# A change to a kernel

A Trainium2 kernel in raw Bass. Each change is traced through the code before it is run; then its result is given, and at the end why.

## The inputs

From the reference program:

~~~python
kernel_name = 'mk_dlrm_tower_d1_rec_r8_3b22b2'
~~~

The reference program's inputs, by name, type and shape:

~~~text
dense_ctx: float32 [2048, 16]
ids: int32 [2048, 27]
tbl_0: float32 [1000, 128]
tbl_1: float32 [12500, 128]
tbl_2: float32 [1250, 128]
tbl_3: float32 [125000, 128]
tbl_4: float32 [12500, 128]
tbl_5: float32 [1000, 128]
tbl_6: float32 [1000, 128]
tbl_7: float32 [12500, 128]
tbl_8: float32 [1250, 128]
tbl_9: float32 [12500, 128]
tbl_10: float32 [1250, 128]
tbl_11: float32 [12500, 128]
tbl_12: float32 [12500, 128]
tbl_13: float32 [12500, 128]
tbl_14: float32 [1250, 128]
tbl_15: float32 [1000, 128]
tbl_16: float32 [12500, 128]
tbl_17: float32 [12500, 128]
tbl_18: float32 [1000, 128]
tbl_19: float32 [1000, 128]
tbl_20: float32 [1000, 128]
tbl_21: float32 [1000, 128]
tbl_22: float32 [1000, 128]
tbl_23: float32 [1000, 128]
tbl_24: float32 [1000, 128]
tbl_25: float32 [1000, 128]
tbl_26: float32 [1000, 128]
W_top1: float32 [3823, 512]
b_top1: float32 [512]
W_top2: float32 [512, 256]
b_top2: float32 [256]
W_top3: float32 [256, 1]
~~~

## The kernel

This version passes the check below.

~~~python
import concourse.bass as bass
from concourse import mybir
from contextlib import ExitStack
def dlrm_tower_kernel(nc, dense_ctx, ids, tables, w_top1, b_top1, w_top2, b_top2, w_top3, out):
    fp32 = mybir.dt.float32
    fp32r = mybir.dt.float32r
    i32 = mybir.dt.int32
    ALU = mybir.AluOpType
    ACT = mybir.ActivationFunctionType
    P = 128
    BATCH, NF = ids.shape
    D = tables[0].shape[1]
    NCTX = dense_ctx.shape[1]
    K1, H1 = w_top1.shape
    H2 = w_top2.shape[1]
    TILES = BATCH // P
    NPAIR = NF * (NF - 1) // 2
    NCOL = NPAIR + NCTX + 1
    assert D == P and K1 == NF * D + NCOL - 1 and H1 == 512 and BATCH % P == 0
    GF = 4
    GROUPS = [list(range(f, min(f + GF, NF))) for f in range(0, NF, GF)]
    NG = len(GROUPS)
    COL_CHUNKS = [(c, min(P, NCOL - c)) for c in range(0, NCOL, P)]
    NCC = len(COL_CHUNKS)
    FULL = NCOL // P
    REST = NCOL - FULL * P
    W1_CHUNKS = NF + NCC
    K2 = H1 // P
    PER = H1 // H2
    W_CHUNKS = W1_CHUNKS + K2 // PER
    STAGES = 6
    Q = 32
    NJ = P // Q
    GE = NF + 1
    XW = 2 * GE
    QB = 2
    UNIT = 2 * QB
    UNITS = Q // UNIT
    ctx = ExitStack()
    with ctx:
        def sb(name, shape, dt=fp32):
            return ctx.enter_context(nc.sbuf_tensor(name, shape, dt))
        def ps(name, shape):
            return ctx.enter_context(nc.psum_tensor(name, shape, fp32))
        def sem(name):
            return ctx.enter_context(nc.semaphore(name))
        w_hi = sb("w_hi", [P, W_CHUNKS, H1], fp32r)
        w_lo = sb("w_lo", [P, W_CHUNKS, H1], fp32r)
        emb_x = sb("emb_x", [P, 2, P, Q], fp32r)
        emb = sb("emb", [P, NF * D])
        g_buf = sb("g_buf", [P, 2 * Q * XW])
        gram = sb("gram", [P, NF, NF])
        cols = sb("cols", [P, NCOL])
        ctx_rows = sb("ctx_rows", [P, TILES, NCTX])
        cols_hi = sb("cols_hi", [P, NCC * P], fp32r)
        cols_lo = sb("cols_lo", [P, NCC * P], fp32r)
        h1 = sb("h1", [P, H1])
        h1_hi = sb("h1_hi", [P, H1], fp32r)
        h1_lo = sb("h1_lo", [P, H1], fp32r)
        h2 = sb("h2", [P, H2])
        b2_rows = sb("b2_rows", [P, H2])
        w3_rows = sb("w3_rows", [P, H2])
        ident = sb("ident", [P, P])
        idx = sb("idx", [P, TILES, NF], i32)
        y = sb("y", [P, TILES])
        g_raw = g_buf[:, 0:Q * XW].rearrange("p (q n) -> p q n", n=XW)
        g_turned = g_buf[:, Q * XW:2 * Q * XW].rearrange("p (n f) -> p n f", f=Q)
        stage = g_buf[:, 0:STAGES * H1].rearrange("p (s n) -> p s n", s=STAGES)
        ps_t = ps("ps_t", [P, 2, GF * P])
        ps_acc = ps("ps_acc", [P, 2, H1])
        ps_gram = ps("ps_gram", [P, 2, 512])
        ps_late = ps("ps_late", [P, 512])
        ps_h2 = ps("ps_h2", [P, 512])
        s_ids = sem("s_ids")
        s_ctx = sem("s_ctx")
        s_const = sem("s_const")
        s_w_raw = [sem(f"s_w_raw{s}") for s in range(STAGES)]
        s_gather = [sem(f"s_gather{g}") for g in range(NG)]
        s_zero = sem("s_zero")
        s_ident = sem("s_ident")
        s_pads = sem("s_pads")
        s_ones = sem("s_ones")
        s_w_hi = sem("s_w_hi")
        s_w_lo = sem("s_w_lo")
        s_pe_t = sem("s_pe_t")
        s_emb_hi = sem("s_emb_hi")
        s_emb_lo = sem("s_emb_lo")
        s_emb_mm = sem("s_emb_mm")
        s_gram = sem("s_gram")
        s_act_raw = sem("s_act_raw")
        s_dve_raw = sem("s_dve_raw")
        s_turned = sem("s_turned")
        s_sum = sem("s_sum")
        s_cols = sem("s_cols")
        s_cols_t = sem("s_cols_t")
        s_cols_hi = sem("s_cols_hi")
        s_cols_lo = sem("s_cols_lo")
        s_acc = sem("s_acc")
        s_h1 = sem("s_h1")
        s_h1_t = sem("s_h1_t")
        s_h1_hi = sem("s_h1_hi")
        s_h1_lo = sem("s_h1_lo")
        s_l2 = sem("s_l2")
        s_h2 = sem("s_h2")
        s_y = sem("s_y")
        s_stored = sem("s_stored")
        def emb_part(part, f):
            return emb_x[:, part, :, f]
        def group_part(part, g):
            return emb_x[:, part, :, GROUPS[g][0]:GROUPS[g][-1] + 1]
        def turned_bank(n, g):
            return ps_t[:, n % 2, 0:GF * P].rearrange("p (b f) -> p b f", f=GF)[:, :, 0:len(GROUPS[g])]
        def gram_weights(q):
            return emb_x[:, 0, NJ * q:NJ * (q + 1), :].rearrange("p j f -> p (j f)")
        def gram_stream(q):
            return emb_x[:, :, NJ * q:NJ * (q + 1), 0:GE].rearrange("p x j f -> p j x f")
        def raw_blocks(j, k):
            rows = slice(j * Q, (j + 1) * Q)
            source = ps_gram[rows, :, 0:QB * NJ * XW].rearrange("p b (q n) -> p b q n", q=QB)
            target = g_raw[rows, k * UNIT:(k + 1) * UNIT, :].rearrange("p (b q) n -> p b q n", q=QB)
            return target, source[:, :, :, j * XW:(j + 1) * XW]
        block = ctx.enter_context(nc.Block())
        @block.sync
        def _(sp):
            def load_weights(c):
                s = c % STAGES
                if c >= STAGES:
                    sp.wait_ge(s_w_lo, c - STAGES + 1)
                if c < W1_CHUNKS:
                    rows = min(P, K1 - c * P)
                    sp.dma_start(stage[0:rows, s, :],
                                 w_top1[c * P:c * P + rows, :]).then_inc(s_w_raw[s], 16)
                    if rows < P:
                        sp.dma_start(stage[rows:rows + 1, s, :],
                                     b_top1.rearrange("(o n) -> o n", o=1)).then_inc(s_w_raw[s], 16)
                else:
                    k = (c - W1_CHUNKS) * PER
                    sp.dma_start(stage[:, s, :].rearrange("p (k n) -> p k n", k=PER),
                                 w_top2[k * P:(k + PER) * P, :].rearrange("(k p) n -> p k n", p=P)
                                 ).then_inc(s_w_raw[s], 16)
            sp.dma_start(idx[:, :, :].rearrange("p t f -> p (t f)"),
                         ids.rearrange("(p t) f -> p (t f)", t=TILES)).then_inc(s_ids, 16)
            for c in range(W_CHUNKS):
                load_weights(c)
            rows = dense_ctx.rearrange("(q j t) c -> j q (t c)", j=NJ, t=TILES)
            for j in range(NJ):
                sp.dma_start(ctx_rows[j * Q:(j + 1) * Q, :, :].rearrange("p t c -> p (t c)"),
                             rows[j, :, :]).then_inc(s_ctx, 16)
            sp.wait_ge(s_y, TILES)
            sp.dma_start(out.rearrange("(p t) o -> p (t o)", t=TILES),
                         y[:, :]).then_inc(s_stored, 16)
            sp.wait_ge(s_stored, 16)
        @block.gpsimd
        def _(pool):
            pool.memset(ident[:, :], 0.0).then_inc(s_zero, 1)
            pool.wait_ge(s_zero, 1)
            pool.affine_select(out=ident[:, :], in_=ident[:, :], compare_op=ALU.not_equal, fill=1.0,
                               base=0, pattern=[[-1, P]], channel_multiplier=1).then_inc(s_ident, 1)
            pool.wait_ge(s_ids, 16)
            for t in range(TILES):
                for g in range(NG):
                    if t > 0:
                        pool.wait_ge(s_pe_t, NG * (t - 1) + g + 1)
                    for f in GROUPS[g]:
                        pool.indirect_dma_start(
                            out=emb[:, f * D:(f + 1) * D], out_offset=None, in_=tables[f],
                            in_offset=bass.IndirectOffsetOnAxis(ap=idx[:, t, f:f + 1], axis=0)
                        ).then_inc(s_gather[g], 16)
        @block.tensor
        def _(pe):
            def turn_group(t, g):
                n = NG * t + g
                pe.wait_ge(s_gather[g], (t + 1) * 16 * len(GROUPS[g]))
                if n >= 2:
                    pe.wait_ge(s_emb_lo, n - 1)
                for i, f in enumerate(GROUPS[g]):
                    last = pe.transpose(turned_bank(n, g)[:, :, i], emb[:, f * D:(f + 1) * D],
                                        ident[:, :])
                last.then_inc(s_pe_t, 1)
            def split_product(acc, x_hi, x_lo, c, lo, hi, start, stop):
                rows = x_hi.shape[0]
                pe.matmul(acc, x_hi, w_hi[0:rows, c, lo:hi], start=start, stop=False)
                pe.matmul(acc, x_hi, w_lo[0:rows, c, lo:hi], start=False, stop=False)
                return pe.matmul(acc, x_lo, w_hi[0:rows, c, lo:hi], start=False, stop=stop)
            def multiply(t, f):
                g = f // GF
                if f == 0 and t >= 2:
                    pe.wait_ge(s_h1, t - 1)
                if f == GROUPS[g][0]:
                    pe.wait_ge(s_emb_lo, NG * t + g + 1)
                    if t == 0:
                        pe.wait_ge(s_w_lo, GROUPS[g][-1] + 1)
                last = split_product(ps_acc[:, t % 2, :], emb_part(0, f), emb_part(1, f), f, 0, H1,
                                     start=(f == 0), stop=False)
                if f == GROUPS[g][-1]:
                    last.then_inc(s_emb_mm, 1)
            def multiply_group(t, g):
                for f in GROUPS[g]:
                    multiply(t, f)
            def gram_unit(t, k):
                if k == 0:
                    pe.wait_ge(s_emb_lo, NG * t + NG)
                    if t == 0:
                        pe.wait_ge(s_pads, 1)
                if UNITS * t + k > 0:
                    pe.wait_ge(s_act_raw, UNITS * t + k)
                    pe.wait_ge(s_dve_raw, UNITS * t + k)
                for i in range(UNIT):
                    q = k * UNIT + i
                    last = pe.matmul(
                        ps_gram[:, i // QB, (i % QB) * NJ * XW:(i % QB + 1) * NJ * XW],
                        gram_weights(q), gram_stream(q), start=True, stop=True)
                last.then_inc(s_gram, 1)
            def turn_columns(t):
                pe.wait_ge(s_cols, t + 1)
                if t == 0:
                    pe.wait_ge(s_ones, 1)
                for n, (c, k) in enumerate(COL_CHUNKS):
                    turned = ps_late[0:k, n * P:(n + 1) * P].rearrange("p (q j) -> p j q", j=NJ)
                    last = pe.transpose(turned, cols[:, c:c + k], ident[:, :])
                last.then_inc(s_cols_t, 1)
            def multiply_columns(t):
                pe.wait_ge(s_cols_hi, t + 1)
                pe.wait_ge(s_cols_lo, t + 1)
                if t == 0:
                    pe.wait_ge(s_w_lo, W_CHUNKS)
                for n, (c, k) in enumerate(COL_CHUNKS):
                    last = split_product(ps_acc[:, t % 2, :], cols_hi[0:k, n * P:(n + 1) * P],
                                         cols_lo[0:k, n * P:(n + 1) * P], NF + n, 0, H1,
                                         start=False, stop=(n == NCC - 1))
                last.then_inc(s_acc, 1)
            def turn_h1(t):
                pe.wait_ge(s_h1, t + 1)
                for k in range(K2):
                    last = pe.transpose(ps_late[:, k * P:(k + 1) * P], h1[:, k * P:(k + 1) * P],
                                        ident[:, :])
                last.then_inc(s_h1_t, 1)
            def layer_2(t):
                pe.wait_ge(s_h1_hi, t + 1)
                pe.wait_ge(s_h1_lo, t + 1)
                if t > 0:
                    pe.wait_ge(s_h2, t)
                for k in range(K2):
                    last = split_product(ps_h2[:, 0:H2], h1_hi[:, k * P:(k + 1) * P],
                                         h1_lo[:, k * P:(k + 1) * P], W1_CHUNKS + k // PER,
                                         (k % PER) * H2, (k % PER + 1) * H2,
                                         start=(k == 0), stop=(k == K2 - 1))
                last.then_inc(s_l2, 1)
            BEFORE_UNIT = [2, 2, 1, 1, 1, 2, 1, 1]
            assert len(BEFORE_UNIT) == UNITS and sum(BEFORE_UNIT) == NF - 4 * GF
            pe.wait_ge(s_ident, 1)
            turn_group(0, 0)
            turn_group(0, 1)
            for t in range(TILES):
                multiply_group(t, 0)
                turn_group(t, 2)
                multiply_group(t, 1)
                turn_group(t, 3)
                multiply_group(t, 2)
                if t > 0:
                    turn_columns(t - 1)
                turn_group(t, 4)
                if t > 0:
                    multiply_columns(t - 1)
                multiply_group(t, 3)
                turn_group(t, 5)
                if t > 0:
                    turn_h1(t - 1)
                turn_group(t, 6)
                f = 4 * GF
                for k in range(UNITS):
                    for _ in range(BEFORE_UNIT[k]):
                        multiply(t, f)
                        f += 1
                    gram_unit(t, k)
                    if t + 1 < TILES and k in (4, 6):
                        turn_group(t + 1, (k - 4) // 2)
                if t > 0:
                    layer_2(t - 1)
            t = TILES - 1
            turn_columns(t)
            multiply_columns(t)
            turn_h1(t)
            layer_2(t)
        @block.scalar
        def _(act):
            def split_weights(c):
                rows = P if c != W1_CHUNKS - 1 else REST
                loads = c // STAGES + 1 + (c == W1_CHUNKS - 1)
                act.wait_ge(s_w_raw[c % STAGES], 16 * loads)
                act.activation(w_hi[0:rows, c, :], stage[0:rows, c % STAGES, :],
                               ACT.Copy).then_inc(s_w_hi, 1)
            def split_group(t, g):
                n = NG * t + g
                act.wait_ge(s_pe_t, n + 1)
                if t > 0:
                    act.wait_ge(s_emb_mm, n - NG + 1)
                    act.wait_ge(s_gram, UNITS * t)
                act.activation(group_part(0, g), turned_bank(n, g),
                               ACT.Copy).then_inc(s_emb_hi, 1)
            def split_columns(t):
                act.wait_ge(s_cols_t, t + 1)
                if t > 0:
                    act.wait_ge(s_acc, t)
                act.activation(cols_hi[:, 0:FULL * P], ps_late[:, 0:FULL * P], ACT.Copy)
                act.activation(cols_hi[0:REST, FULL * P:NCC * P], ps_late[0:REST, FULL * P:NCC * P],
                               ACT.Copy).then_inc(s_cols_hi, 1)
            def relu_h1(t):
                act.wait_ge(s_acc, t + 1)
                if t > 0:
                    act.wait_ge(s_h1_t, t)
                act.activation(h1[:, :], ps_acc[:, t % 2, :], ACT.Relu).then_inc(s_h1, 1)
            def split_h1(t):
                act.wait_ge(s_h1_t, t + 1)
                if t > 0:
                    act.wait_ge(s_l2, t)
                act.activation(h1_hi[:, :], ps_late[:, :], ACT.Copy).then_inc(s_h1_hi, 1)
            def take_blocks(t, k):
                act.wait_ge(s_gram, UNITS * t + k + 1)
                if k == 0:
                    if t == 0:
                        act.wait_ge(s_w_lo, W_CHUNKS)
                    else:
                        act.wait_ge(s_turned, t)
                for j in (0, 1):
                    target, source = raw_blocks(j, k)
                    last = act.activation(target, source, ACT.Copy)
                last.then_inc(s_act_raw, 1)
            act.dma_start(b2_rows[:, :], b_top2.partition_broadcast(P)).then_inc(s_const, 16)
            act.dma_start(w3_rows[:, :],
                          w_top3.rearrange("k o -> (k o)").partition_broadcast(P)
                          ).then_inc(s_const, 16)
            for t in range(TILES):
                for g in range(NG):
                    if t == 0:
                        for c in GROUPS[g]:
                            split_weights(c)
                    split_group(t, g)
                    if t > 0 and g == 3:
                        split_columns(t - 1)
                    if t > 0 and g == 4:
                        relu_h1(t - 1)
                    if t > 0 and g == 5:
                        split_h1(t - 1)
                if t == 0:
                    for c in range(NF, W_CHUNKS):
                        split_weights(c)
                for k in range(UNITS):
                    take_blocks(t, k)
            split_columns(TILES - 1)
            relu_h1(TILES - 1)
            split_h1(TILES - 1)
        @block.vector
        def _(dve):
            def split_weights(c):
                rows = P if c != W1_CHUNKS - 1 else REST
                dve.wait_ge(s_w_hi, c + 1)
                dve.tensor_tensor(w_lo[0:rows, c, :], stage[0:rows, c % STAGES, :],
                                  w_hi[0:rows, c, :].bitcast(fp32),
                                  ALU.subtract).then_inc(s_w_lo, 1)
            def split_group(t, g):
                n = NG * t + g
                dve.wait_ge(s_emb_hi, n + 1)
                dve.tensor_tensor(group_part(1, g), turned_bank(n, g),
                                  group_part(0, g).bitcast(fp32),
                                  ALU.subtract).then_inc(s_emb_lo, 1)
            def take_blocks(t, k):
                dve.wait_ge(s_gram, UNITS * t + k + 1)
                if t == 0 and k == 0:
                    dve.wait_ge(s_w_lo, W_CHUNKS)
                for j in (2, 3):
                    target, source = raw_blocks(j, k)
                    last = dve.tensor_copy(target, source)
                last.then_inc(s_dve_raw, 1)
            def turn_blocks(t):
                dve.wait_ge(s_act_raw, UNITS * (t + 1))
                dve.wait_ge(s_dve_raw, UNITS * (t + 1))
                dve.transpose(g_turned.rearrange("p n f -> p (n f)"),
                              g_raw.rearrange("p q n -> p n q")).then_inc(s_turned, 1)
            def add_parts(t):
                dve.wait_ge(s_turned, t + 1)
                dve.tensor_tensor(gram[:, :, :], g_turned[:, 0:NF, 0:NF],
                                  g_turned[:, GE:GE + NF, 0:NF], ALU.add).then_inc(s_sum, 1)
            def pack_pairs(t, f_from, f_to):
                if f_from == 0:
                    dve.wait_ge(s_sum, t + 1)
                    if t == 0:
                        dve.wait_ge(s_ctx, 16 * NJ)
                    else:
                        dve.wait_ge(s_cols_t, t)
                    dve.tensor_copy(cols[:, NPAIR:NPAIR + NCTX], ctx_rows[:, t, :])
                for f in range(f_from, f_to):
                    c = f * (NF - 1) - f * (f - 1) // 2
                    last = dve.tensor_tensor(cols[:, c:c + NF - 1 - f], gram[:, f + 1:NF, f],
                                             g_turned[:, GE + f, f + 1:NF], ALU.add)
                if f_to == NF - 1:
                    last.then_inc(s_cols, 1)
            def split_columns(t):
                dve.wait_ge(s_cols_hi, t + 1)
                dve.tensor_tensor(cols_lo[:, 0:FULL * P], ps_late[:, 0:FULL * P],
                                  cols_hi[:, 0:FULL * P].bitcast(fp32), ALU.subtract)
                rest = slice(FULL * P, NCC * P)
                dve.tensor_tensor(cols_lo[0:REST, rest], ps_late[0:REST, rest],
                                  cols_hi[0:REST, rest].bitcast(fp32),
                                  ALU.subtract).then_inc(s_cols_lo, 1)
            def split_h1(t):
                dve.wait_ge(s_h1_hi, t + 1)
                dve.tensor_tensor(h1_lo[:, :], ps_late[:, :], h1_hi[:, :].bitcast(fp32),
                                  ALU.subtract).then_inc(s_h1_lo, 1)
            def layer_3(t):
                if t == 0:
                    dve.wait_ge(s_const, 32)
                dve.wait_ge(s_l2, t + 1)
                dve.tensor_tensor(h2[:, :], ps_h2[:, 0:H2], b2_rows[:, :],
                                  ALU.add).then_inc(s_h2, 1)
                dve.wait_ge(s_h2, t + 1)
                dve.scalar_tensor_tensor(out=h2[:, :], in0=h2[:, :], scalar=0.0,
                                         in1=w3_rows[:, :], op0=ALU.max, op1=ALU.mult,
                                         accum_out=y[:, t:t + 1]).then_inc(s_y, 1)
            dve.memset(emb_x[:, :, :, NF:Q].bitcast(fp32), 0.0).then_inc(s_pads, 1)
            dve.memset(cols[:, NCOL - 1:NCOL], 1.0).then_inc(s_ones, 1)
            for t in range(TILES):
                for g in range(NG):
                    if t == 0:
                        for c in GROUPS[g]:
                            split_weights(c)
                    split_group(t, g)
                    if t > 0:
                        if g == 0:
                            turn_blocks(t - 1)
                        if g == 1:
                            add_parts(t - 1)
                            pack_pairs(t - 1, 0, 10)
                        if g == 2:
                            pack_pairs(t - 1, 10, NF - 1)
                            if t > 1:
                                layer_3(t - 2)
                        if g == 3:
                            split_columns(t - 1)
                        if g == 5:
                            split_h1(t - 1)
                if t == 0:
                    for c in range(NF, W_CHUNKS):
                        split_weights(c)
                for k in range(UNITS):
                    take_blocks(t, k)
            t = TILES - 1
            turn_blocks(t)
            add_parts(t)
            pack_pairs(t, 0, NF - 1)
            split_columns(t)
            layer_3(t - 1)
            split_h1(t)
            layer_3(t)
N_TABLES = 27
_INS = (["dense_ctx", "ids"] + [f"tbl_{i}" for i in range(N_TABLES)]
        + ["W_top1", "b_top1", "W_top2", "b_top2", "W_top3"])
def kernel(**inputs):
    import numpy as np
    import concourse.bacc as bacc
    from concourse.bass_utils import run_bass_kernel_spmd
    nc = bacc.Bacc("TRN2", target_bir_lowering=False, num_devices=1)
    arrays, aps = {}, {}
    for name in _INS:
        a = np.ascontiguousarray(inputs[name])
        arrays[f"in_{name}"] = a
        aps[name] = nc.dram_tensor(f"in_{name}", a.shape, mybir.dt.from_np(a.dtype),
                                   kind="ExternalInput").ap()
    batch = inputs["ids"].shape[0]
    out = nc.dram_tensor("out", (batch, 1), mybir.dt.float32, kind="ExternalOutput").ap()
    dlrm_tower_kernel(nc, aps["dense_ctx"], aps["ids"], [aps[f"tbl_{i}"] for i in range(N_TABLES)],
                      aps["W_top1"], aps["b_top1"], aps["W_top2"], aps["b_top2"], aps["W_top3"], out)
    r = run_bass_kernel_spmd(nc, [arrays], core_ids=[0])
    return r.results[0]["out"]
~~~

## The check

Each version is built for the chip and then run in the instruction-level simulator with its race detector on. The run must end, and the outputs must be finite and agree with the reference within bounds. A version can fail by a data race, a semaphore race, a deadlock, NaN or inf, wrong values, a read of memory that it has not written, or a refusal by the build. The simulator fills memory that was never written with NaN and refuses most reads of bytes that still belong to an earlier tile.

## Change 1, to the kernel above

~~~diff
--- before.py
+++ after.py
@@ -34,8 +34,8 @@
     GE = NF + 1
     XW = 2 * GE
     QB = 2
-    UNIT = 2 * QB
-    UNITS = Q // UNIT
+    UNITS = Q // QB
+    BANKS = 3
     ctx = ExitStack()
     with ctx:
         def sb(name, shape, dt=fp32):
@@ -68,9 +68,8 @@
         stage = g_buf[:, 0:STAGES * H1].rearrange("p (s n) -> p s n", s=STAGES)
         ps_t = ps("ps_t", [P, 2, GF * P])
         ps_acc = ps("ps_acc", [P, 2, H1])
-        ps_gram = ps("ps_gram", [P, 2, 512])
+        ps_gram = ps("ps_gram", [P, BANKS, 512])
         ps_late = ps("ps_late", [P, 512])
-        ps_h2 = ps("ps_h2", [P, 512])
         s_ids = sem("s_ids")
         s_ctx = sem("s_ctx")
         s_const = sem("s_const")
@@ -114,11 +113,11 @@
             return emb_x[:, 0, NJ * q:NJ * (q + 1), :].rearrange("p j f -> p (j f)")
         def gram_stream(q):
             return emb_x[:, :, NJ * q:NJ * (q + 1), 0:GE].rearrange("p x j f -> p j x f")
-        def raw_blocks(j, k):
+        def raw_blocks(t, j, k):
             rows = slice(j * Q, (j + 1) * Q)
-            source = ps_gram[rows, :, 0:QB * NJ * XW].rearrange("p b (q n) -> p b q n", q=QB)
-            target = g_raw[rows, k * UNIT:(k + 1) * UNIT, :].rearrange("p (b q) n -> p b q n", q=QB)
-            return target, source[:, :, :, j * XW:(j + 1) * XW]
+            bank = (UNITS * t + k) % BANKS
+            source = ps_gram[rows, bank, 0:QB * NJ * XW].rearrange("p (q n) -> p q n", q=QB)
+            return g_raw[rows, k * QB:(k + 1) * QB, :], source[:, :, j * XW:(j + 1) * XW]
         block = ctx.enter_context(nc.Block())
         @block.sync
         def _(sp):
@@ -202,17 +201,20 @@
                     pe.wait_ge(s_emb_lo, NG * t + NG)
                     if t == 0:
                         pe.wait_ge(s_pads, 1)
-                if UNITS * t + k > 0:
-                    pe.wait_ge(s_act_raw, UNITS * t + k)
-                    pe.wait_ge(s_dve_raw, UNITS * t + k)
-                for i in range(UNIT):
-                    q = k * UNIT + i
+                n = UNITS * t + k
+                if n >= BANKS:
+                    pe.wait_ge(s_act_raw, n - BANKS + 1)
+                    pe.wait_ge(s_dve_raw, n - BANKS + 1)
+                for i in range(QB):
+                    q = k * QB + i
                     last = pe.matmul(
-                        ps_gram[:, i // QB, (i % QB) * NJ * XW:(i % QB + 1) * NJ * XW],
+                        ps_gram[:, n % BANKS, i * NJ * XW:(i + 1) * NJ * XW],
                         gram_weights(q), gram_stream(q), start=True, stop=True)
                 last.then_inc(s_gram, 1)
             def turn_columns(t):
                 pe.wait_ge(s_cols, t + 1)
+                if t > 0:
+                    pe.wait_ge(s_h2, t)
                 if t == 0:
                     pe.wait_ge(s_ones, 1)
                 for n, (c, k) in enumerate(COL_CHUNKS):
@@ -238,15 +240,13 @@
             def layer_2(t):
                 pe.wait_ge(s_h1_hi, t + 1)
                 pe.wait_ge(s_h1_lo, t + 1)
-                if t > 0:
-                    pe.wait_ge(s_h2, t)
                 for k in range(K2):
-                    last = split_product(ps_h2[:, 0:H2], h1_hi[:, k * P:(k + 1) * P],
+                    last = split_product(ps_late[:, 0:H2], h1_hi[:, k * P:(k + 1) * P],
                                          h1_lo[:, k * P:(k + 1) * P], W1_CHUNKS + k // PER,
                                          (k % PER) * H2, (k % PER + 1) * H2,
                                          start=(k == 0), stop=(k == K2 - 1))
                 last.then_inc(s_l2, 1)
-            BEFORE_UNIT = [2, 2, 1, 1, 1, 2, 1, 1]
+            BEFORE_UNIT = [2, 1, 1, 0, 1, 1, 0, 1, 1, 0, 1, 1, 0, 1, 0, 0]
             assert len(BEFORE_UNIT) == UNITS and sum(BEFORE_UNIT) == NF - 4 * GF
             pe.wait_ge(s_ident, 1)
             turn_group(0, 0)
@@ -273,8 +273,8 @@
                         multiply(t, f)
                         f += 1
                     gram_unit(t, k)
-                    if t + 1 < TILES and k in (4, 6):
-                        turn_group(t + 1, (k - 4) // 2)
+                    if t + 1 < TILES and k in (8, 12):
+                        turn_group(t + 1, (k - 8) // 4)
                 if t > 0:
                     layer_2(t - 1)
             t = TILES - 1
@@ -323,7 +323,7 @@
                     else:
                         act.wait_ge(s_turned, t)
                 for j in (0, 1):
-                    target, source = raw_blocks(j, k)
+                    target, source = raw_blocks(t, j, k)
                     last = act.activation(target, source, ACT.Copy)
                 last.then_inc(s_act_raw, 1)
             act.dma_start(b2_rows[:, :], b_top2.partition_broadcast(P)).then_inc(s_const, 16)
@@ -369,7 +369,7 @@
                 if t == 0 and k == 0:
                     dve.wait_ge(s_w_lo, W_CHUNKS)
                 for j in (2, 3):
-                    target, source = raw_blocks(j, k)
+                    target, source = raw_blocks(t, j, k)
                     last = dve.tensor_copy(target, source)
                 last.then_inc(s_dve_raw, 1)
             def turn_blocks(t):
@@ -411,7 +411,7 @@
                 if t == 0:
                     dve.wait_ge(s_const, 32)
                 dve.wait_ge(s_l2, t + 1)
-                dve.tensor_tensor(h2[:, :], ps_h2[:, 0:H2], b2_rows[:, :],
+                dve.tensor_tensor(h2[:, :], ps_late[:, 0:H2], b2_rows[:, :],
                                   ALU.add).then_inc(s_h2, 1)
                 dve.wait_ge(s_h2, t + 1)
                 dve.scalar_tensor_tensor(out=h2[:, :], in0=h2[:, :], scalar=0.0,
@@ -447,9 +447,9 @@
             t = TILES - 1
             turn_blocks(t)
             add_parts(t)
+            layer_3(t - 1)
             pack_pairs(t, 0, NF - 1)
             split_columns(t)
-            layer_3(t - 1)
             split_h1(t)
             layer_3(t)
 N_TABLES = 27
~~~

### Trace

1. The diff, hunk by hunk.
   - Constants: `UNIT` is removed, `UNITS = Q // QB`, `BANKS = 3`.
   - PSUM: `ps_gram` goes from 2 banks to 3, and `ps_h2` is removed.
   - `raw_blocks(t, j, k)`: one bank and two q per unit.
   - `gram_unit`: bank `n % BANKS`, waits at `n - BANKS + 1`, two matmuls.
   - `turn_columns`: new wait on `s_h2 >= t`.
   - `layer_2`: output moves to `ps_late[:, 0:H2]`, and its `s_h2` wait goes.
   - `BEFORE_UNIT` has a new list, and the early `turn_group` calls are at k 8 and 12.
   - ACT and DVE `take_blocks` pass t.
   - `layer_3` reads `ps_late`.
   - Tail: `layer_3(t - 1)` moves before `pack_pairs`.

2. Constants. There are 27 tables, so NF = 27, GE = 28, XW = 56, NJ = 4, Q = 32, NG = 7 and UNITS = 16. The new list has 16 entries: 2+1+1+0+1+1+0+1+1+0+1+1+0+1+0+0 = 11 = 27 - 16, so both asserts hold. No printed use of `UNIT` or `ps_h2` survives.

3. PSUM space. `ps_t` takes 2 banks (4·128 fp32 each), `ps_acc` 2, `ps_gram` 3 and `ps_late` 1. The total is 8 × 2048 = 16384 bytes per partition, exactly the eight banks that the Trainium skill's PSUM page gives. It fits with nothing to spare.

4. Gram output shape. Each matmul writes NJ·XW = 224 columns. Slots i = 0 and 1 cover 0:224 and 224:448, inside 512. Both use `start=True` in one bank. Does the second clear damage the first? It clears bits and not data, and neither product accumulates, so the first 224 columns keep their values.

5. Mapping. `q = k * QB + i` on PE lands in bank (16t+k)%3, slot i. `raw_blocks` reads the same bank as [32, 2, 448/2] and picks columns j·56:(j+1)·56, giving [32, 2, 56]. The target `g_raw[rows, k * QB:(k + 1) * QB, :]` is also [32, 2, 56]. For k = 15 it covers q 30:32, the end of Q. Every q is written once per j.

6. Bank reuse. Can PE write a bank still being read?
   - n = 0, 1, 2 use fresh banks.
   - n = 3 waits for `s_act_raw >= 1` and `s_dve_raw >= 1`, so unit 0 in bank 0 is read out.
   - n = 16 (t = 1, k = 0, bank 1) waits for 14, so units 0..13 are done, and unit 13 was the last in bank 1.
   - In general n - 2 completed units include n - 3.
   
   Each increment rides on the second of two reads on a strict FIFO engine. While ACT reads quadrants 0 and 1 and DVE quadrants 2 and 3, different quadrants of one bank may be accessed together. PE may run ahead only in the other two banks.

7. Did the old stricter wait cover something else?
   - `emb_x` is overwritten by ACT's `split_group(t, g)` only after `s_gram >= UNITS * t` (16 at t = 1, all gram units of tile 0) and `s_emb_mm`. DVE's part follows through `s_emb_hi`.
   - `g_raw` writes on ACT for t > 0 wait on `s_turned`. DVE's own follow its wait on `s_turned` in `add_parts`, which comes after its transpose in its queue.
   - `turn_blocks` waits for 16(t+1) on both raw semaphores, and each engine increments 16 times a tile.
   - `ps_t` uses `s_emb_lo`, and `ps_acc` uses `s_h1`.
   
   None rested on the gram wait.

8. Early `turn_group(t+1, 0)` after k = 8. It needs `s_emb_lo >= 7(t+1) - 1`, and group 1 after k = 12 needs 7(t+1). Both were already required by `gram_unit(t, 0)`. The gathers for t+1 wait on `s_pe_t` values of tile t, all issued earlier. No cycle arises with ACT, whose `take_blocks` wait only on gram units that PE issues in order.

9. `ps_late` now has three producers. On PE in iteration t the sequence is `turn_columns(t-1)`, `multiply_columns(t-1)`, `turn_h1(t-1)`, `layer_2(t-1)`.
   - Column transposes to h1 transposes: `multiply_columns` waits for `s_cols_hi` and `s_cols_lo` at t, so both column reads are done.
   - h1 transposes to layer 2: `layer_2(t-1)` waits for `s_h1_hi >= t` and `s_h1_lo >= t`, carried by the reads of `ps_late[:, :]`.
   - Layer 2 to the next columns: `turn_columns(t)` in iteration t+1 waits for `s_h2 >= t`. `layer_3(t-1)` raises `s_h2` to t on the very instruction that reads `ps_late[:, 0:H2]`.
   
   `turn_columns(0)` needs no such wait, as nothing preceded it.

10. Is the removed `s_h2` wait in `layer_2` replaced? `layer_2(1)` used to wait for `s_h2 >= 1`. `turn_columns(1)`, earlier in the same PE queue, now waits for that value. Accumulation: `start=(k == 0)` clears the bank's bits. The four k-steps add to columns 0:H2 with no other PE write to that bank between them. No transposed data there is still needed.

11. Deadlock through the new wait.
    - Iteration 2: PE at `turn_columns(1)` needs `s_cols >= 2` and `s_h2 >= 1`. DVE at g == 2 runs `pack_pairs(1, 10, 26)` and then `layer_3(0)`, which needs `s_l2 >= 1` from `layer_2(0)` at the end of PE's iteration 1, before this block. DVE reaches g == 2 with `split_group(2, 2)`, fed by `turn_group(2, 2)`, which PE issues before `turn_columns(1)`.
    - Tail: PE's `turn_columns(T-1)` needs `s_h2 >= T-1`. Would DVE sit in `split_columns(T-1)` first? The moved `layer_3(t - 1)` now precedes `pack_pairs` and `split_columns`, and its `s_l2 >= T-1` comes from the last loop iteration's `layer_2(T-2)`. That closes the cycle question.

12. Neighbours of the moved `layer_3(t - 1)` on DVE. It follows `add_parts(t)`, which writes `gram`. `layer_3` touches `ps_late[:, 0:H2]`, `h2`, `y`, `b2_rows` and `w3_rows`. `pack_pairs` still waits for `s_sum >= t + 1` before reading `gram`. `h2` is written again only in `layer_3(t)`, later in the queue, and its read waits on `s_h2`. The b2 and w3 loads were awaited through `s_const` in `layer_3(0)`.

13. Operands. `layer_3` has one PSUM input and one SBUF input, both from partition 0. `raw_blocks` starts at partitions 0, 32, 64 and 96 with fp32 data. All are legal.

14. Weighing. No fault was met. The riskiest new access is `turn_columns(t)` overwriting the layer 2 sums in `ps_late`, and `pe.wait_ge(s_h2, t)` closes it, with the moved tail call keeping it live. The three-bank rotation is closed by `n - BANKS + 1`. The forecast is a pass.

Verdict before the run: it passes the check (chance of passing: 93 in 100).

### Result

The version passed the check. It also gave the right result on a Trainium2 chip.

## Why change 1 passed

A near version deadlocked:

~~~text
DeadlockException: Deadlock detected!
simulate(): machine quiescent with 18 timeline(s) still parked — deadlock:
  Core 0: PE waits for DVE, DVE waits for ACT, ACT waits for PE.
  Core 0: PE is stuck at I-5177 (Matmult, kernel.py:222): s_h2 (Sem141) 
~~~

From that version to this one:

~~~diff
--- before.py
+++ after.py
@@ -448,7 +448,7 @@
             turn_blocks(t)
             add_parts(t)
+            layer_3(t - 1)
             pack_pairs(t, 0, NF - 1)
             split_columns(t)
-            layer_3(t - 1)
             split_h1(t)
             layer_3(t)
~~~

The easiest place to break is the shared bank `ps_late`. Layer 2 now leaves its sums there, and the next column transposes overwrite them. `pe.wait_ge(s_h2, t)` in `turn_columns` holds PE back until `layer_3(t - 1)` has read `ps_late[:, 0:H2]`, because that read carries `.then_inc(s_h2, 1)`. By code order, this wait is safe only if DVE can reach `layer_3(t - 1)` without needing those transposes.

Inside the loop it can: `layer_3(t - 2)` runs at g == 2, before `split_columns(t - 1)` at g == 3. In the tail, the moved `layer_3(t - 1)` gives the same order.

The near version ran `split_columns(t)` first. DVE then waits for `s_cols_hi` from ACT, ACT's `split_columns` waits for `s_cols_t` from PE, and PE waits for `s_h2` from the `layer_3(t - 1)` queued behind DVE's wait. The message names exactly this ring, "PE waits for DVE, DVE waits for ACT, ACT waits for PE", with PE stuck on `s_h2`. It prints a Matmult, not a function; likely it is the first transpose of the last `turn_columns`.

Moving that one call is the only difference between the versions. The three `ps_gram` banks are kept apart by `n - BANKS + 1` on both raw semaphores.

The trace in hindsight. The forecast was right. Step 11 decided it: it asked whether DVE would sit in `split_columns(T-1)` first and closed the question with the moved `layer_3(t - 1)`. Steps 9 and 10 correctly tied the bank's reuse to `s_h2`.

Step 8 is false where it says ACT's `take_blocks` "wait only on gram units". At k == 0 they also wait for `s_w_lo >= W_CHUNKS` when t is 0, and for `s_turned >= t` otherwise. Those waits make no cycle: the `s_w_lo` increments come from DVE before its own `take_blocks`, and `s_turned` from `turn_blocks(t - 1)` at g == 0.

The passing check settles the tail order and the three-bank rotation in the simulator. The separate chip run gave the right result.

To carry over. When buffers are merged into one PSUM bank and a wait for the last reader moves earlier in the producer's queue, check in the loop and again in the tail that the reader's engine reaches that read before any wait that depends on the held producer.
